# A change to a kernel

A Trainium2 kernel in Tile for eight cores. Each change is traced through the code before it is run; then its result is given, and at the end why.

## The inputs

From the reference program:

~~~python
kernel_name = 'mk_flamingo_gated_d1_seqx_r4_b375f2'
~~~

The reference program's inputs, by name, type and shape, before any split over the cores:

~~~text
x: bfloat16 [4, 512, 512]
ctx_1024: bfloat16 [4, 512, 256]
g_xattn: bfloat16 [1]
g_ffn: bfloat16 [1]
L0_xattn_in_proj_w: bfloat16 [512, 256]
L0_xattn_conv_w: bfloat16 [512, 4]
L0_xattn_conv_b: bfloat16 [512]
L0_xattn_x_proj_w: bfloat16 [48, 512]
L0_xattn_dt_proj_w: bfloat16 [512, 16]
L0_xattn_dt_proj_b: bfloat16 [512]
L0_xattn_A_log: bfloat16 [512, 16]
L0_xattn_D: bfloat16 [512]
L0_ffn_W1: bfloat16 [7, 512, 512]
L0_ffn_Wg: bfloat16 [7, 512, 512]
L0_ffn_W2: bfloat16 [7, 512, 512]
L0_ffn_Ws1: bfloat16 [512, 512]
L0_ffn_Wsg: bfloat16 [512, 512]
L0_ffn_Ws2: bfloat16 [512, 512]
L0_ffn_gate_w: bfloat16 [512, 7]
L0_ffn_gate_b: bfloat16 [7]
L0_ffn_biases: bfloat16 [7]
~~~

## The kernel

This version passes the check below. Parts that the changes do not touch are left out, as marked.

~~~python
import concourse.bass as bass
from concourse import mybir
from concourse.masks import make_identity
from concourse.kernels.custom_comms.mesh import tile_mesh_alltoall_device, tile_mesh_allgather_device
BF = mybir.dt.bfloat16
F32 = mybir.dt.float32
U32 = mybir.dt.uint32
I32 = mybir.dt.int32
ACT = mybir.ActivationFunctionType
ALU = mybir.AluOpType
AX = mybir.AxisListType
GROUPS = [list(range(8))]
B, L, DX, DM, NS, DR = 4, 512, 512, 256, 16, 16
NE = 7
CHUNKS = [(0, 256), (256, 256)]
# ... lines 16 to 19 left out
        "L0_xattn_dt_proj_w": ("core_a", None),
        "L0_xattn_dt_proj_b": ("core_a",),
        "L0_xattn_A_log": ("core_a", None),
        "L0_xattn_D": ("core_a",),
    }
def kernel(tc, ins, outs):
    nc = tc.nc
    out = outs[0]
    V, S, G, T = nc.vector, nc.scalar, nc.gpsimd, nc.tensor
    from contextlib import ExitStack
    with ExitStack() as es:
        const = es.enter_context(tc.sbuf_pool(name="const", bufs=1))
        work = es.enter_context(tc.sbuf_pool(name="work", bufs=2))
        dram = es.enter_context(tc.tile_pool(name="dram", bufs=1, space=bass.MemoryType.DRAM))
        psm = es.enter_context(tc.psum_pool(name="psm", bufs=1))
        ssm_sb = tc.sbuf_pool(name="ssm_sb", bufs=1)
        sp = ssm_sb.__enter__()
# ... lines 37 to 44 stand in the diff
        nc.sync.dma_start(out=cw_bf[:], in_=ins["L0_xattn_conv_w"][:, :].rearrange("(h p t) k -> p h t k", h=2, t=2))
        xp_sb = sp.tile([48, 512], BF, name="xp_sb")
        S.dma_start(out=xp_sb[:], in_=ins["L0_xattn_x_proj_w"][:, :])
        cb_row = sp.tile([128, 512], BF, name="cb_row")
        G.memset(cb_row[:], 0.0)
        nc.sync.dma_start(out=cb_row[0:1, :], in_=ins["L0_xattn_conv_b"][:].unsqueeze(0))
        dtw_sb = sp.tile([128, 2, DR], BF, name="dtw_sb")
        S.dma_start(out=dtw_sb[:], in_=ins["L0_xattn_dt_proj_w"][:, :].rearrange("(p t) r -> p t r", t=2))
        dtwT = sp.tile([DR + 1, 128, 2], BF, name="dtwT")
        nc.sync.dma_start(out=dtwT[DR:DR + 1, :, :].rearrange("o p t -> o (p t)"), in_=ins["L0_xattn_dt_proj_b"][:].unsqueeze(0))
        alog = sp.tile([128, 2, NS], BF, name="alog")
        S.dma_start(out=alog[:], in_=ins["L0_xattn_A_log"][:, :].rearrange("(p t) r -> p t r", t=2))
        bias_bc = const.tile([128, 8], BF, name="bias_bc")
        V.memset(bias_bc[:], -1e30)
        ident = const.tile([128, 128], BF, name="ident")
        make_identity(nc, ident[:])
        pidx_i = const.tile([128, 1], I32, name="pidx_i")
# ... lines 62 to 64 left out
        G.dma_start(out=bias_bc[:, 0:NE], in_=ins["L0_ffn_biases"][:].unsqueeze(0).broadcast_to([128, NE]))
        g_bf = const.tile([128, 2], BF, name="g_bf")
        G.dma_start(out=g_bf[:, 0:1], in_=ins["g_xattn"][:].unsqueeze(0).broadcast_to([128, 1]))
        G.dma_start(out=g_bf[:, 1:2], in_=ins["g_ffn"][:].unsqueeze(0).broadcast_to([128, 1]))
        D_bf = sp.tile([128, 2], BF, name="D_bf")
        G.dma_start(out=D_bf[:], in_=ins["L0_xattn_D"][:].rearrange("(p t) -> p t", t=2))
        gb_col = const.tile([NE, 1], BF, name="gb_col")
        G.dma_start(out=gb_col[:], in_=ins["L0_ffn_gate_b"][:].unsqueeze(1))
        gw_sb = sp.tile([128, 4, NE], BF, name="gw_sb")
        G.dma_start(out=gw_sb[:], in_=ins["L0_ffn_gate_w"][:, :].rearrange("(k p) e -> p k e", p=128))
        xflat = ins["x"][:, :, :].rearrange("b l d -> (b l) d")
        z_sb = sp.tile([128, 2, 512], BF, name="z_sb")
        nc.sync.dma_start(out=z_sb[:], in_=xflat[bass.ds((pid % 4) * 512 + (pid // 4) * 256, 256), :].rearrange("(p t) d -> p t d", t=2))
        xt_sb = []
        for c, (l0, Lc) in enumerate(CHUNKS):
# ... lines 80 to 84 left out
        w1s, wgs, w2s = [None] * 8, [None] * 8, [None] * 8
# ... lines 86 to 93 left out
        def load_all_weights():
# ... lines 95 to 97 left out
        ssm_ps = tc.psum_pool(name="ssm_ps", bufs=1)
        sps = ssm_ps.__enter__()
        def misc(shape, name, dt=F32, bufs=2):
            return psm.tile(shape, dt, name=name, tag="misc", bufs=bufs)
        mhalf = const.tile([128, 1], F32, name="mhalf")
        V.memset(mhalf[:], -0.5)
        halves = sp.tile([128, 256], BF, name="halves")
        G.memset(halves[:], 0.5)
        xpad = sp.tile([128, 4, 3 + 512], BF, name="xpad")
        V.memset(xpad[:, :, 0:3], 0.0)
        pidx = const.tile([128, 1], F32, name="pidx")
        V.tensor_copy(pidx[:], pidx_i[:])
        I4 = sp.tile([128, 128, 4], BF, name="I4")
        V.tensor_copy(I4[:], ident[:].unsqueeze(2).broadcast_to([128, 128, 4]))
        I16 = sp.tile([128, 128, NS], BF, name="I16")
        G.tensor_copy(I16[:], ident[:].unsqueeze(2).broadcast_to([128, 128, NS]))
        dtlo = []
        for c, (l0, Lc) in enumerate(CHUNKS):
# ... lines 116 to 121 stand in the diff
        for i in range(20):
            T.matmul(wps[:], warm[:], warm[:], start=True, stop=True)
        V.tensor_scalar(cw_bf[:], cw_bf[:], 0.5, None, op0=ALU.mult)
        diagcw = sp.tile([128, 4, 128, 4], BF, name="diagcw", tag="diag", bufs=1)
        def mk_diag(e):
            V.tensor_tensor(diagcw[:, e], I4[:], cw_bf[:, e // 2, e % 2, :].unsqueeze(1).broadcast_to([128, 128, 4]), op=ALU.mult)
        mk_diag(0)
        WT = sp.tile([128, 2, 4, 128], BF, name="WT")
        ctxT = sp.tile([128, 2, 512], BF, name="ctxT")
        for dk in range(2):
            pt = sps.tile([128, 4, 128], BF, name="ptw", tag="dbu", bufs=2)
            for e in range(4):
                T.transpose(pt[:, e, :], w_sb[:, e // 2, e % 2, dk * 128:(dk + 1) * 128], ident[:])
            (S.copy if dk else V.tensor_copy)(WT[:, dk], pt[:])
        for hl_ in range(2):
            pt = misc([128, 2, 2, 128], "pt", BF)
            for q in range(2):
                lt = hl_ * 2 + q
                for dk in range(2):
                    T.transpose(pt[:, dk, q, :], ctx_sb[:, lt, dk * 128:(dk + 1) * 128], ident[:])
# ... lines 142 to 150 stand in the diff
            xips[c, ep] = xp2
        def in_proj_ev(c, ep, cp):
            l0, Lc = CHUNKS[c]
            cp(xpad[:, ep * 2:ep * 2 + 2, 3 + l0:3 + l0 + Lc], xips[c, ep][:])
        zst, zrs = [], []
        def z_stats(t):
            st = work.tile([128, 6], F32, name="st")
# ... lines 158 to 171 stand in the diff
            xc = misc([128, 2, Lc], "xc")
            for q in range(2):
                e = ep * 2 + q
                for k in range(4):
                    T.matmul(xc[:, q, :], diagcw[:, e, :, k], xpad[:, e, l0 + k:l0 + k + Lc], start=(k == 0), stop=False)
                T.matmul(xc[:, q, :], cb_row[:, bass.ds((e // 2) * 256 + e % 2, 128, step=2)], halves[:, 0:Lc], start=False, stop=True)
            xcs[c, ep] = xc
        def conv_th(c, ep):
            xc = xcs[c, ep]
            th = work.tile([128, 2, CHUNKS[c][1]], BF, name="th")
            S.activation(th[:], xc[:], ACT.Tanh)
            xcs[c, ep] = xc, th
        def conv_u(c, ep):
            xc, th = xcs[c, ep]
            V.scalar_tensor_tensor(u[c][:, ep * 2:ep * 2 + 2, :], th[:], 1.0, xc[:], op0=ALU.add, op1=ALU.mult)
        for ep in range(2):
            in_proj_mm(0, ep)
            in_proj_ev(0, ep, S.copy if ep else V.tensor_copy)
        xpT = sp.tile([128, 4, 48], BF, name="xpT")
        xq = sps.tile([128, 4, 48], BF, name="xq", tag="y", bufs=1)
        for e in range(4):
            T.transpose(xq[:, e, :], xp_sb[:, bass.ds((e // 2) * 256 + e % 2, 128, step=2)], ident[0:48, 0:48])
        mk_diag(1)
        conv_mm(0, 0)
        An = sp.tile([128, 2, NS], F32, name="An")
        S.activation(An[:], alog[:], ACT.Exp)
        tg = const.tile([128, 2], F32, name="tg")
        S.activation(tg[:], g_bf[:], ACT.Tanh)
        conv_th(0, 0)
        mk_diag(2)
        mk_diag(3)
        conv_mm(0, 1)
        conv_th(0, 1)
        S.preload_act_table_set("natural_log_exp_and_others")
        V.tensor_copy(xpT[:], xq[:])
# ... lines 207 to 222 stand in the diff
        def xproj_mm(c):
            l0, Lc = CHUNKS[c]
            xd = misc([48, Lc], "xd")
            for e in range(4):
                T.matmul(xd[:], xpT[:, e, :], u[c][:, e, :], start=(e == 0), stop=(e == 3))
            nq = Lc // 128
            bt = misc([128, nq, NS], "bt")
            for q in range(nq):
                for e in range(4):
# ... lines 232 to 238 stand in the diff
            cb_t = sp.tile([128, NS // 2, Lc], BF, name=f"cbc{c}_{i}", tag=f"cbc{(2 * c + i) % 3}", bufs=1)
            nc.sync.dma_start(out=cb_t[:], in_=crows[c][i * 8:(i + 1) * 8, :].unsqueeze(0).broadcast_to([128, NS // 2, Lc]))
            cbc[c].append(cb_t)
        def xproj_bc(c):
            l0, Lc = CHUNKS[c]
            nq = Lc // 128
            bt_sb = sp.tile([128, nq, NS], BF, name=f"BT{c}")
            S.copy(bt_sb[:], bts[c][:])
            BT.append(bt_sb)
            crow = sp.tile([48, Lc], BF, name=f"crow{c}")
            S.copy(crow[32:48, :], xds[c][32:48, :])
            crow_d = dram.tile([NS, Lc], BF, name=f"crow_d{c}")
            nc.sync.dma_start(out=crow_d[:], in_=crow[32:48, :])
            crows.append(crow_d)
            cbc.append([])
            for i in range(2 if c == 0 else 1):
                load_c(c, i)
        def own_u(c):
            o = sp.tile([128, 2, CHUNKS[c][1]], BF, name=f"uo{c}")
            V.tensor_copy(o[:], u[c][:, bass.ds(half_v * 2, 2), :])
            uo.append(o)
        delta, du, duT, dps, xms = [], [], [], [], []
        def dt_mm(c):
            l0, Lc = CHUNKS[c]
            dp = misc([128, 2, Lc], "dp")
            dps.append(dp)
            for t in range(2):
# ... lines 266 to 285 stand in the diff
        def duT_mm(c, t):
            nq = CHUNKS[c][1] // 128
            tp = misc([128, nq, 128], "tp", BF)
            for q in range(nq):
                T.transpose(tp[:, q, :], du[c][:, t, q * 128:(q + 1) * 128], ident[:])
            tps_[c, t] = tp
        def duT_ev(c, t, cp):
            cp(duT[c][:, :, t, :], tps_[c, t][:])
        def mk_a0(c):
            for t in range(2):
                a = sp.tile([128, NS], BF, name=f"a0_{c}_{t}")
                S.activation(a[:], An[:, t, :], ACT.Exp, scale=delta[c][:, t, 0:1])
                a0[c, t] = a
        db = []
        def alloc_db(c):
            db.append([sp.tile([128, 128, NS], BF, name=f"db{c}_{q}", **(dict(tag="diag", bufs=1) if (c, q) == (1, 0) else {})) for q in range(CHUNKS[c][1] // 128)])
        alloc_db(0)
        def mk_db(c, q, n0, n1, eng):
            eng.tensor_tensor(db[c][q][:, :, n0:n1], I16[:, :, n0:n1], BT[c][:, q, n0:n1].unsqueeze(1).broadcast_to([128, 128, n1 - n0]), op=ALU.mult)
        xproj_mm(0)
        V.tensor_scalar(An[:], An[:], -1.0, None, op0=ALU.mult)
        tgh = const.tile([128, 2], F32, name="tgh")
        V.tensor_scalar(tgh[:], tg[:], 0.5, None, op0=ALU.mult)
        xproj_dtlo(0)
        dt_mm(0)
# ... lines 311 to 321 stand in the diff
        duT_mm(0, 0)
# ... lines 323 to 335 stand in the diff
            S.activation(zt[:], zns[t][:], ACT.Tanh, scale=0.5)
# ... lines 337 to 361 stand in the diff
            for kt in range(4):
                T.transpose(gq[:, kt, :], gw_sb[:, kt, :], ident[:])
            gT = sp.tile([NE, 4, 128], BF, name="gT")
            S.copy(gT[:], gq[:])
            gp = misc([128, 4, NE], "gp")
            for kt in range(4):
                T.matmul(gp[:, kt, :], gT[:, kt, :], sel8[0:NE, 0:NE], start=True, stop=True)
            S.copy(gwp[:], gp[:])
        a0h = {}
        GN = 4
        NG = NS // GN
        groups = [(c, t, g) for c in range(len(CHUNKS)) for t in range(2) for g in range(NG)]
        dAs, pbs, hs, hcs, ys, sends, recvs = {}, {}, {}, {}, {}, {}, {}
# ... lines 375 to 382 stand in the diff
        def mk_dBu(i):
            c, t, g = groups[i]
            Lc = CHUNKS[c][1]
            nq, per_bank = Lc // 128, 512 // Lc
            pb = sps.tile([128, GN, Lc], F32, name="pb", tag="dbu", bufs=2)
            for j in range(GN // per_bank):
                n0 = g * GN + j * per_bank
                js = slice(j * per_bank, (j + 1) * per_bank)
                for q in range(nq):
                    T.matmul(pb[:, js, q * 128:(q + 1) * 128], duT[c][:, q, t, :], db[c][q][:, :, n0:n0 + per_bank].rearrange("p l n -> p n l"),
                             start=(q == 0), stop=(q == nq - 1 and not c), skip_group_check=True)
                if c:
                    T.matmul(pb[:, js, 0:1], ident[:], a0h[c, t][:, n0:n0 + per_bank].unsqueeze(2), start=False, stop=True, skip_group_check=True)
            pbs[i] = pb
        def scan(i):
            c, t, g = groups[i]
            h = sp.tile([128, GN, CHUNKS[c][1]], BF, name="h", bufs=6)
            V.tensor_tensor_scan(h[:].rearrange("p a b -> p (a b)"), dAs[i][:].rearrange("p a b -> p (a b)"),
                                 pbs[i][:].rearrange("p a b -> p (a b)"), 0.0, op0=ALU.mult, op1=ALU.add)
            hs[i] = h
        def mk_hc(i):
# ... lines 404 to 410 stand in the diff
            gs = slice(g * GN, (g + 1) * GN)
            if (c + 1, t) not in a0h:
                a0h[c + 1, t] = const.tile([128, NS], BF, name=f"a0h{c}_{t}")
            G.tensor_tensor(a0h[c + 1, t][:, gs], a0[c + 1, t][:, gs], hs[i][:, :, CHUNKS[c][1] - 1], op=ALU.mult)
        def mk_y(i):
            c, t, g = groups[i]
            Lc = CHUNKS[c][1]
            if g == 0:
                ys[c, t] = sps.tile([128, Lc], F32, name="y", tag="y", bufs=1)
                T.matmul(ys[c, t][:], diagD[:, t, :], uo[c][:, t, :], start=True, stop=False)
            for j in range(GN):
                T.matmul(ys[c, t][:], ident[:], hcs[i][:, j, :], start=False, stop=(g == NG - 1 and j == GN - 1))
        def mk_send(c, t):
            l0, Lc = CHUNKS[c]
            if t == 0:
                sends[c] = const.tile([128, 8, 2, Lc // 8], BF, name=f"send{c}")
            V.scalar_tensor_tensor(sends[c][:, :, t, :], ys[c, t][:].rearrange("p (s l) -> p s l", s=8), tgh[:, 0:1],
# ... lines 428 to 432 left out
        x1s, xnT, wbc, outp = {}, {}, {}, {}
        def route_steps(c):
            l0, Lc = CHUNKS[c]
            n = Lc // 8
            tk = 4 * n
            st_ = {}
            def r0():
                recv = recvs[c]
                rv = work.tile([128, 2, 2, 4, n], BF, name="rv")
                for h in range(2):
                    V.tensor_copy(rv[:, h], recv[:, h * 4:(h + 1) * 4].rearrange("p b t l -> p t b l"))
                xp_ = misc([tk, 512], "x1p")
                T.matmul(xp_[:], ident[0:tk, 0:tk], xt_sb[c][:], start=True, stop=False, skip_group_check=True)
                for kt in range(4):
                    T.matmul(xp_[:, bass.ds((kt // 2) * 256 + kt % 2, 128, step=2)], rv[:, kt // 2, kt % 2].rearrange("p b l -> p (b l)"), ident[:], start=False, stop=(kt == 3), skip_group_check=True)
                st_["xp"] = xp_
            def r1():
                st = work.tile([tk, 6], F32, name="st2")
                V.bn_stats(st[:], st_["xp"][:])
                x1 = const.tile([tk, 512], F32, name=f"x1{c}")
                S.copy(x1[:], st_["xp"][:])
                x1s[c] = x1
                st_["st"] = st
            def r2():
                mv = work.tile([tk, 2], F32, name="mv2")
                V.bn_aggr(mv[:], st_["st"][:])
                ve = work.tile([tk, 1], F32, name="ve")
                V.tensor_scalar(ve[:], mv[:, 1:2], 1e-5, None, op0=ALU.add)
# ... lines 461 to 469 stand in the diff
                st_["xnp"] = xnp
# ... lines 471 to 476 stand in the diff
                T.matmul(lg[:], gb_col[:].broadcast_to([NE, tk]), sel8[0:NE, 0:NE], start=False, stop=True)
                xnT[c] = xn
                st_["lg"] = lg
            def r5():
                lg = st_["lg"]
                mx = work.tile([tk, 1], F32, name="mx")
                V.tensor_reduce(mx[:], lg[:], axis=AX.X, op=ALU.max, negate=True)
                pe = work.tile([tk, 8], F32, name="pe")
                G.memset(pe[:], 0.0)
                ps_ = work.tile([tk, 1], F32, name="psx")
                S.activation(pe[:, 0:NE], lg[:], ACT.Exp, bias=mx[:], accum_out=ps_[:])
                st_["pe"], st_["ps"] = pe, ps_
            def r6():
                pe = st_["pe"]
                rp = work.tile([tk, 1], F32, name="rp")
                V.reciprocal(rp[:], st_["ps"][:])
                bi = work.tile([tk, 8], F32, name="bi")
                V.scalar_tensor_tensor(bi[:], pe[:], rp[:], bsort[0:tk, :], op0=ALU.mult, op1=ALU.add)
                b8 = work.tile([tk, 8], F32, name="b8")
                V.max(b8[:], bi[:])
                wm = work.tile([tk, 8], F32, name="wm")
                ws = work.tile([tk, 1], F32, name="ws")
                V.scalar_tensor_tensor(wm[:], bi[:], b8[:, 2:3], pe[:], op0=ALU.is_ge, op1=ALU.mult, accum_out=ws[:])
# ... lines 500 to 513 stand in the diff
                else:
                    outp[c] = sps.tile([tk, 512], F32, name=f"outp{c}", tag="y", bufs=1)
            return [r0, r1, r2, r3, r4, r5, r6]
# ... lines 517 to 544 stand in the diff
                T.matmul(outp[c][:], hids[c, s][:, ht, :], w2s[s][:, ht, :], start=(first and ht == 0), stop=False, skip_group_check=True)
        def finish(c, tail):
# ... lines 547 to 589 stand in the diff
            if 0 <= i + LB < n_g and i + LB >= 0:
# ... lines 591 to 599 stand in the diff
                c, t, g = groups[k]
                if g == NG - 1:
# ... lines 602 to 623 stand in the diff
        def optional(c, s):
            if s >= NE:
                return
            with tc.If(nact > s):
                ex_xw(c, s, V)
                ex_mm(c, s)
                ex_act(c, s)
                ex_dve(c, s)
                ex_w2(c, s, False)
                optional(c, s + 1)
        with tc.sbuf_pool(name="tail_sb", bufs=1) as tail:
            nact_s = nc.sync.value_load(nact_i[0:1, 0:1], min_val=3, max_val=7)
            for s in range(NR, NE):
                load_routed(s, tail, cond=nact_s > s, bounds_check="skip_entire_dma")
# ... lines 638 to 653 stand in the diff
        ssm_ps.__exit__(None, None, None)
~~~

## The check

Each version is built for the chip and then run in the instruction-level simulator with its race detector on. The run must end, and the outputs must be finite and agree with the reference within bounds. A version can fail by a data race, a semaphore race, a deadlock, NaN or inf, wrong values, a read of memory that it has not written, or a refusal by the build. The simulator fills memory that was never written with NaN and refuses most reads of bytes that still belong to an earlier tile. Tile gives a tile its slot at its first write; tiles of one tag take their slots in the order in which the code first writes them, while other ready work may be reordered; a deadlock over slots is found when the kernel is built. The race detector takes semaphore waits and drains, with what follows from them, as order. Queue order serves between TensorE's matmuls and transposes, except in the row-tile case below; on another engine it does not order a compute instruction's write after an earlier compute instruction's read, whatever the distance. It also counts as data races, when nothing orders them, two engines on one PSUM bank and 32-partition quadrant, reads included; two matmuls from different row tiles of one tiling mode into one bank and quadrant; and two Pool instructions in which different Q7 cores both read or both write the same 16 partitions, the cores being counted from each operand's start partition. A wait on an engine's compute instruction covers its earlier compute instructions. Most reads of SBUF or PSUM bytes last written under another tensor's name are refused, padding included.

## Change 1, to the kernel above

~~~diff
--- before.py
+++ after.py
@@ -37,8 +37,8 @@
         S.preload_act_table_set("exp_and_others")
         order = tc.manual_schedule()
         order.__enter__()
-        ctx_sb = sp.tile([128, 4, DM], BF, name="ctx_sb")
-        w_sb = sp.tile([128, 2, 2, DM], BF, name="w_sb")
+        ctx_sb = sp.tile([128, 4, DM], BF, name="ctx_sb", tag="cdl", bufs=1)
+        w_sb = sp.tile([128, 2, 2, DM], BF, name="w_sb", tag="wsz", bufs=1)
         nc.sync.dma_start(out=w_sb[:], in_=ins["L0_xattn_in_proj_w"][:, :].rearrange("(h p t) d -> p h t d", h=2, t=2))
         S.dma_start(out=ctx_sb[:], in_=ins["ctx_1024"][0].rearrange("(t p) d -> p t d", p=128))
         cw_bf = sp.tile([128, 2, 2, 4], BF, name="cw_bf")
@@ -116,6 +116,16 @@
             dl = sp.tile([DR + 1, Lc], BF, name=f"dtlo{c}")
             G.memset(dl[:], 1.0)
             dtlo.append(dl)
+        dA_bufs = []
+        for i in range(5):
+            d = sp.tile([128, 4, 256], F32, name=f"dA{i}")
+            G.memset(d[:, :, 0:1], 0.0)
+            dA_bufs.append(d)
+        diagD = sp.tile([128, 2, 128], BF, name="diagD")
+        Dv = sp.tile([128, 2], F32, name="Dv")
+        G.tensor_copy(Dv[:], D_bf[:])
+        for t in range(2):
+            G.tensor_scalar(diagD[:, t, :], ident[:], Dv[:, t:t + 1], None, op0=ALU.mult)
         warm = sp.tile([128, 128], BF, name="warm")
         V.memset(warm[:], 0.0)
         wps = misc([128, 128], "wps")
@@ -142,9 +152,9 @@
             (S.copy if hl_ else V.tensor_copy)(ctxT[:, :, hl_ * 256:hl_ * 256 + 256], pt[:].rearrange("p a b c -> p a (b c)"))
         u = [sp.tile([128, 4, Lc], BF, name=f"u{c}") for c, (l0, Lc) in enumerate(CHUNKS)]
         xips = {}
-        def in_proj_mm(c, ep):
-            l0, Lc = CHUNKS[c]
-            xp2 = sps.tile([128, 2, Lc], F32, name="xip", tag="dbu", bufs=2)
+        def in_proj_mm(c, ep, **kw):
+            l0, Lc = CHUNKS[c]
+            xp2 = sps.tile([128, 2, Lc], F32, name="xip", **(kw or dict(tag="dbu", bufs=2)))
             for q in range(2):
                 for dk in range(2):
                     T.matmul(xp2[:, q, :], WT[:, dk, ep * 2 + q, :], ctxT[:, dk, l0:l0 + Lc], start=(dk == 0), stop=(dk == 1))
@@ -158,14 +168,25 @@
             V.bn_stats(st[:], z_sb[:, t, :])
             zst.append(st)
         def z_rstd():
+            mvs, ves = [], []
             for t in range(2):
-                mv = work.tile([128, 2], F32, name="mv")
-                V.bn_aggr(mv[:], zst[t][:])
-                ve = work.tile([128, 1], F32, name="zve")
-                V.tensor_scalar(ve[:], mv[:, 1:2], 1e-5, None, op0=ALU.add)
+                mvs.append(work.tile([128, 2], F32, name="mv"))
+                ves.append(work.tile([128, 1], F32, name="zve"))
+            for t in range(2):
+                V.bn_aggr(mvs[t][:], zst[t][:])
+            V.max(bsort[:], bias_bc[:])
+            for t in range(2):
+                V.tensor_scalar(ves[t][:], mvs[t][:, 1:2], 1e-5, None, op0=ALU.add)
+            for t in range(2):
                 rs = work.tile([128, 1], F32, name="rs")
-                G.tensor_tensor(rs[:], ve[:], mhalf[:], op=ALU.pow)
-                zrs.append((mv, rs))
+                G.tensor_tensor(rs[:], ves[t][:], mhalf[:], op=ALU.pow)
+                zrs.append((mvs[t], rs))
+            V.max_index(bidx[:], bsort[:], bias_bc[:])
+            V.tensor_scalar(thr[:], bsort[:, 2:3], -1.001, None, op0=ALU.add)
+            V.tensor_copy(bidx_f[:], bidx[:])
+            V.tensor_scalar(cand[:], bsort[:], thr[:], 0.0, op0=ALU.is_ge, op1=ALU.add, accum_out=nact_f[:])
+            V.tensor_scalar(sel8[:], bidx_f[0:8, :], pidx[0:8, :], None, op0=ALU.is_equal)
+            V.tensor_copy(nact_i[:], nact_f[:])
         xcs = {}
         def conv_mm(c, ep):
             l0, Lc = CHUNKS[c]
@@ -207,16 +228,22 @@
         dq = sps.tile([DR, 2, 128], BF, name="dq", tag="y", bufs=1)
         for t in range(2):
             T.transpose(dq[:, t, :], dtw_sb[:, t, :], ident[:])
-        for ep in range(2):
-            in_proj_mm(1, ep)
+        in_proj_mm(1, 0)
+        in_proj_ev(1, 0, S.copy)
         z_stats(0)
         conv_u(0, 0)
+        V.tensor_copy(dtwT[0:DR, :, :].rearrange("r p t -> r t p"), dq[:])
+        in_proj_mm(1, 1, tag="y", bufs=1)
         z_stats(1)
-        V.tensor_copy(dtwT[0:DR, :, :].rearrange("r p t -> r t p"), dq[:])
         conv_u(0, 1)
-        z_rstd()
         bsort = const.tile([128, 8], BF, name="bsort")
         bidx = const.tile([128, 8], U32, name="bidx")
+        thr = const.tile([128, 1], F32, name="thr")
+        cand = const.tile([128, 8], F32, name="cand")
+        nact_f = const.tile([128, 1], F32, name="nact_f")
+        nact_i = const.tile([128, 1], I32, name="nact_i")
+        bidx_f = const.tile([128, 8], F32, name="bidx_f")
+        sel8 = const.tile([8, 8], BF, name="sel8")
         uo, cbc, BT = [], [], []
         a0 = {}
         xds, bts = {}, {}
@@ -232,7 +259,7 @@
                     T.matmul(bt[:, q, :], u[c][:, e, q * 128:(q + 1) * 128], xpT[:, e, 16:32], start=(e == 0), stop=(e == 3))
             xds[c], bts[c] = xd, bt
         def xproj_dtlo(c):
-            V.tensor_copy(dtlo[c][0:DR, :], xds[c][0:DR, :])
+            (S.copy if c else V.tensor_copy)(dtlo[c][0:DR, :], xds[c][0:DR, :])
         crows = []
         def load_c(c, i):
             Lc = CHUNKS[c][1]
@@ -266,20 +293,18 @@
                 T.matmul(dp[:, t, :], dtwT[:, :, t], dtlo[c][:], start=True, stop=True)
         def dt_clamp(c):
             l0, Lc = CHUNKS[c]
-            xm = sp.tile([128, 2, Lc], F32, name=f"delta{c}")
+            xm = sp.tile([128, 2, Lc], F32, name=f"delta{c}", **(dict(tag="cdl", bufs=1) if c else {}))
             xms.append(xm)
             delta.append(xm)
-            for t in range(2):
-                V.tensor_scalar(xm[:, t, :], dps[c][:, t, :], 30.0, None, op0=ALU.min)
             du.append(sp.tile([128, 2, Lc], BF, name=f"du{c}"))
             duT.append(sp.tile([128, Lc // 128, 2, 128], BF, name=f"duT{c}"))
         def soft_act(c):
             for t in range(2):
-                S.activation(xms[c][:, t, :], xms[c][:, t, :], ACT.Exp)
-            for t in range(2):
+                S.activation(xms[c][:, t, :], dps[c][:, t, :], ACT.Abs)
+                S.activation(xms[c][:, t, :], xms[c][:, t, :], ACT.Exp, scale=-1.0)
                 S.activation(xms[c][:, t, :], xms[c][:, t, :], ACT.Ln, bias=1.0)
         def soft_max(c, t):
-            V.tensor_tensor(delta[c][:, t, :], dps[c][:, t, :], xms[c][:, t, :], op=ALU.max)
+            V.scalar_tensor_tensor(delta[c][:, t, :], dps[c][:, t, :], 0.0, xms[c][:, t, :], op0=ALU.max, op1=ALU.add)
         def mk_du(c, t, eng):
             eng.tensor_tensor(du[c][:, t, :], delta[c][:, t, :], uo[c][:, t, :], op=ALU.mult)
         tps_ = {}
@@ -311,11 +336,10 @@
         xproj_bc(0)
         own_u(0)
         dt_clamp(0)
-        in_proj_ev(1, 0, S.copy)
+        z_rstd()
         for g in range(4):
             mk_db(0, 1, 4 * g, 4 * g + 4, G)
         mk_db(0, 0, 0, 4, V)
-        in_proj_ev(1, 1, V.tensor_copy)
         soft_act(0)
         soft_max(0, 0)
         mk_du(0, 0, V)
@@ -323,13 +347,14 @@
         soft_max(0, 1)
         duT_ev(0, 0, V.tensor_copy)
         mk_du(0, 1, V)
-        duT_mm(0, 1)
-        sz = sp.tile([128, 2, 512], BF, name="sz")
+        sz = sp.tile([128, 2, 512], BF, name="sz", tag="wsz", bufs=1)
         zns, zts = [], []
         def sz_norm(t):
             mv, rs = zrs[t]
+            nb = work.tile([128, 1], F32, name="nb")
+            V.scalar_tensor_tensor(nb[:], mv[:, 0:1], -1.0, rs[:], op0=ALU.mult, op1=ALU.mult)
             zn = work.tile([128, 512], BF, name="zn")
-            V.tensor_scalar(zn[:], z_sb[:, t, :], mv[:, 0:1], rs[:], op0=ALU.subtract, op1=ALU.mult)
+            S.activation(zn[:], z_sb[:, t, :], ACT.Identity, scale=rs[:], bias=nb[:])
             zns.append(zn)
         def sz_th(t):
             zt = work.tile([128, 512], BF, name="zt")
@@ -337,25 +362,6 @@
             zts.append(zt)
         def sz_mul(t):
             V.scalar_tensor_tensor(sz[:, t, :], zts[t][:], 1.0, zns[t][:], op0=ALU.add, op1=ALU.mult)
-        diagD = sp.tile([128, 2, 128], BF, name="diagD")
-        def make_route_consts():
-            Dv = const.tile([128, 2], F32, name="Dv")
-            G.tensor_copy(Dv[:], D_bf[:])
-            for t in range(2):
-                G.tensor_scalar(diagD[:, t, :], ident[:], Dv[:, t:t + 1], None, op0=ALU.mult)
-        make_route_consts()
-        thr = const.tile([128, 1], F32, name="thr")
-        cand = const.tile([128, 8], F32, name="cand")
-        nact_f = const.tile([128, 1], F32, name="nact_f")
-        nact_i = const.tile([128, 1], I32, name="nact_i")
-        bidx_f = const.tile([128, 8], F32, name="bidx_f")
-        sel8 = const.tile([8, 8], BF, name="sel8")
-        def make_order():
-            V.tensor_scalar(thr[:], bsort[:, 2:3], -1.001, None, op0=ALU.add)
-            V.tensor_scalar(cand[:], bsort[:], thr[:], 0.0, op0=ALU.is_ge, op1=ALU.add, accum_out=nact_f[:])
-            V.tensor_copy(nact_i[:], nact_f[:])
-            V.tensor_copy(bidx_f[:], bidx[:])
-            V.tensor_scalar(sel8[:], bidx_f[0:8, :], pidx[0:8, :], None, op0=ALU.is_equal)
         gwp = const.tile([128, 4, NE], BF, name="gwp")
         def make_gate():
             gq = misc([NE, 4, 128], "gq", BF)
@@ -375,8 +381,7 @@
         def mk_dA(i):
             c, t, g = groups[i]
             Lc = CHUNKS[c][1]
-            dA = sp.tile([128, GN, Lc], F32, name="dA", bufs=5)
-            G.memset(dA[:, :, 0:1], 0.0)
+            dA = dA_bufs[i % 5]
             for j in range(GN):
                 S.activation(dA[:, j, 1:Lc], delta[c][:, t, 1:Lc], ACT.Exp, scale=An[:, t, g * GN + j:g * GN + j + 1])
             dAs[i] = dA
@@ -404,7 +409,7 @@
             c, t, g = groups[i]
             gs = slice(g * GN, (g + 1) * GN)
             hc = sp.tile([128, GN, CHUNKS[c][1]], BF, name="hc", bufs=3)
-            G.tensor_tensor(hc[:], hs[i][:], cbc[c][g * GN // 8][:, (g * GN) % 8:(g * GN) % 8 + GN, :], op=ALU.mult)
+            (V if i == len(groups) - 1 else G).tensor_tensor(hc[:], hs[i][:], cbc[c][g * GN // 8][:, (g * GN) % 8:(g * GN) % 8 + GN, :], op=ALU.mult)
             hcs[i] = hc
         def carry(i):
             c, t, g = groups[i]
@@ -461,9 +466,14 @@
                 r = work.tile([tk, 1], F32, name="r")
                 G.tensor_tensor(r[:], ve[:], mhalf[0:tk, 0:1], op=ALU.pow)
                 st_["mv"], st_["r"] = mv, r
-            def r3():
-                xr = work.tile([tk, 512], BF, name="xr")
-                V.tensor_scalar(xr[:], x1s[c][:], st_["mv"][:, 0:1], st_["r"][:], op0=ALU.subtract, op1=ALU.mult)
+            def r3(part=None):
+                if part is not True:
+                    xr = work.tile([tk, 512], BF, name="xr")
+                    V.tensor_scalar(xr[:], x1s[c][:], st_["mv"][:, 0:1], st_["r"][:], op0=ALU.subtract, op1=ALU.mult)
+                    st_["xr"] = xr
+                    if part is False:
+                        return
+                xr = st_["xr"]
                 xnp = misc([128, 4, tk], "xnp", BF)
                 for kt in range(4):
                     T.transpose(xnp[:, kt, :], xr[:, kt * 128:(kt + 1) * 128], ident[0:tk, 0:tk])
@@ -471,6 +481,9 @@
             def r4():
                 xn = const.tile([128, 4, tk], BF, name=f"xnT{c}")
                 S.copy(xn[:], st_["xnp"][:])
+                xw = const.tile([128, 4, tk], BF, name=f"xw{c}7", bufs=1)
+                S.activation(xw[:], st_["xnp"][:], ACT.Copy, scale=tgh[:, 1:2])
+                xws[c, 7] = xw
                 lg = misc([tk, NE], "lg")
                 for kt in range(4):
                     T.matmul(lg[:], xn[:, kt, :], gwp[:, kt, :], start=(kt == 0), stop=False)
@@ -500,14 +513,13 @@
                 V.reciprocal(ws[:], ws[:])
                 wf = work.tile([tk, 8], BF, name="wf")
                 V.tensor_scalar(wf[:], wm[:], ws[:], tgh[0:tk, 1:2], op0=ALU.mult, op1=ALU.mult)
-                V.tensor_copy(wf[:, 7:8], tgh[0:tk, 1:2])
                 wb = const.tile([128, 8, tk], BF, name=f"wbc{c}")
-                for q in (1, 0):
+                for q in (0, 1):
                     wbp = misc([128, 4, tk], "wbp")
-                    for j in range(4):
+                    for j in range(4 - q):
                         s = q * 4 + j
                         T.matmul(wbp[:, j, :], wf[:, s:s + 1].broadcast_to([tk, 128]), ident[0:tk, 0:tk], start=True, stop=True)
-                    S.copy(wb[:, q * 4:(q + 1) * 4, :], wbp[:])
+                    S.copy(wb[:, q * 4:q * 4 + 4 - q, :], wbp[:, 0:4 - q, :])
                 wbc[c] = wb
                 if c == 0:
                     outp[c] = psm.tile([tk, 512], F32, name=f"outp{c}", tag=f"outp{c}", bufs=1)
@@ -517,28 +529,34 @@
         xws, hpss, ths, hids = {}, {}, {}, {}
         def ex_xw(c, s, eng):
             tk = CHUNKS[c][1] // 2
-            xw = const.tile([128, 4, tk], BF, name="xw", tag="xw", bufs=2)
+            xw = const.tile([128, 4, tk], BF, name="xw", tag="xw", bufs=3)
             eng.tensor_tensor(xw[:], xnT[c][:], wbc[c][:, s, :].unsqueeze(1).broadcast_to([128, 4, tk]), op=ALU.mult)
             xws[c, s] = xw
-        def ex_mm(c, s):
+        def ex_mm(c, s, i=None):
             tk = CHUNKS[c][1] // 2
-            hps = sps.tile([128, 2, 4, tk], F32, name="hps", tag="dbu", bufs=2)
-            for i, (w, xx) in enumerate(((w1s, xnT[c]), (wgs, xws[c, s]))):
+            if not i:
+                if (c, s) == (1, 7):
+                    hpss[c, s] = [misc([128, 4, tk], f"hps_{q}")[:] for q in range(2)]
+                else:
+                    hp = sps.tile([128, 2, 4, tk], F32, name="hps", tag="dbu", bufs=2)
+                    hpss[c, s] = [hp[:, q] for q in range(2)]
+            hps = hpss[c, s]
+            for i_ in ((0, 1) if i is None else (i,)):
+                w, xx = ((w1s, xnT[c]), (wgs, xws.get((c, s))))[i_]
                 for ht in range(4):
                     for kt in range(4):
-                        T.matmul(hps[:, i, ht, :], w[s][:, kt, ht * 128:(ht + 1) * 128], xx[:, kt, :], start=(kt == 0), stop=(kt == 3))
-            hpss[c, s] = hps
+                        T.matmul(hps[i_][:, ht, :], w[s][:, kt, ht * 128:(ht + 1) * 128], xx[:, kt, :], start=(kt == 0), stop=(kt == 3))
         def ex_act(c, s):
             tk = CHUNKS[c][1] // 2
-            th = const.tile([128, 4, tk], BF, name="eth", tag="eth", bufs=2)
-            S.activation(th[:], hpss[c, s][:, 0], ACT.Tanh, scale=0.5)
+            th = const.tile([128, 4, tk], BF, name="eth", **(dict(tag="eth17", bufs=1) if (c, s) == (1, 7) else dict(tag="eth", bufs=2)))
+            S.activation(th[:], hpss[c, s][0], ACT.Tanh, scale=0.5)
             ths[c, s] = th
         def ex_dve(c, s):
             tk = CHUNKS[c][1] // 2
             sl = const.tile([128, 4, tk], BF, name="esl", tag="esl", bufs=2)
-            V.scalar_tensor_tensor(sl[:], ths[c, s][:], 1.0, hpss[c, s][:, 0], op0=ALU.add, op1=ALU.mult)
+            V.scalar_tensor_tensor(sl[:], ths[c, s][:], 1.0, hpss[c, s][0], op0=ALU.add, op1=ALU.mult)
             hid = const.tile([128, 4, tk], BF, name="hid", tag="hid", bufs=2)
-            V.tensor_tensor(hid[:], sl[:], hpss[c, s][:, 1], op=ALU.mult)
+            V.tensor_tensor(hid[:], sl[:], hpss[c, s][1], op=ALU.mult)
             hids[c, s] = hid
         def ex_w2(c, s, first):
             for ht in range(4):
@@ -547,43 +565,44 @@
             l0, Lc = CHUNKS[c]
             n = Lc // 8
             tk = 4 * n
-            ob = tail.tile([tk, 512], BF, name=f"ob{c}")
-            V.tensor_tensor(ob[:], outp[c][:], x1s[c][:], op=ALU.add)
-            ev = tail.tile([tk, 8, 512], BF, name=f"every{c}")
-            tile_mesh_allgather_device(tc, ev[:], ob[:], "R p f -> S p R f", replica_groups=GROUPS)
-            for b in range(4):
-                eng = nc.sync if b % 2 else nc.scalar
-                eng.dma_start(out=out[b, l0:l0 + Lc, :].rearrange("(r j) d -> j r d", r=8), in_=ev[b * n:(b + 1) * n])
-        def sort_bias():
-            V.max_with_indices(bsort[:], bidx[:], bias_bc[:])
-            make_order()
+            for q in range(2):
+                qs = slice(q * 256, (q + 1) * 256)
+                ob = tail.tile([tk, 256], BF, name=f"ob{c}_{q}")
+                V.tensor_tensor(ob[:], outp[c][:, qs], x1s[c][:, qs], op=ALU.add)
+                ev = tail.tile([tk, 8, 256], BF, name=f"every{c}_{q}")
+                tile_mesh_allgather_device(tc, ev[:], ob[:], "R p f -> S p R f", replica_groups=GROUPS)
+                for b in range(4):
+                    eng = nc.sync if b % 2 else nc.scalar
+                    eng.dma_start(out=out[b, l0:l0 + Lc, qs].rearrange("(r j) d -> j r d", r=8), in_=ev[b * n:(b + 1) * n])
         R0, R1 = route_steps(0), route_steps(1)
         L0 = [7] + list(range(NR))
         extra = {
-            -1: [lambda: duT_ev(0, 1, S.copy), lambda: mk_db(0, 0, 4, 8, V)],
-            0: [lambda: mk_db(0, 0, 8, 16, V), lambda: conv_mm(1, 0), lambda: S.preload_act_table_set("exp_and_others"), lambda: conv_th(1, 0),
-                lambda: sz_norm(0), sort_bias, load_all_weights],
-            1: [lambda: conv_u(1, 0), lambda: sz_norm(1), lambda: conv_mm(1, 1), lambda: conv_th(1, 1), lambda: sz_th(0), lambda: sz_th(1),
+            -1: [lambda: duT_mm(0, 1), lambda: mk_db(0, 0, 4, 8, V), lambda: duT_ev(0, 1, S.copy)],
+            0: [lambda: mk_db(0, 0, 8, 16, V), lambda: in_proj_ev(1, 1, S.copy), lambda: conv_mm(1, 0), lambda: S.preload_act_table_set("exp_and_others"),
+                lambda: conv_th(1, 0), lambda: sz_norm(0), lambda: sz_norm(1), load_all_weights],
+            1: [lambda: conv_u(1, 0), lambda: conv_mm(1, 1), lambda: conv_th(1, 1), lambda: sz_th(0), lambda: sz_th(1),
                 lambda: S.preload_act_table_set("natural_log_exp_and_others")],
             2: [lambda: conv_u(1, 1), lambda: xproj_mm(1), lambda: sz_mul(0)],
-            3: [lambda: xproj_dtlo(1), lambda: dt_mm(1), lambda: xproj_bc(1), lambda: own_u(1), lambda: sz_mul(1)],
-            4: [lambda: dt_clamp(1), lambda: soft_act(1)],
-            5: [lambda: soft_max(1, 0), lambda: mk_du(1, 0, V), lambda: duT_mm(1, 0), lambda: soft_max(1, 1), lambda: mk_du(1, 1, V), lambda: duT_mm(1, 1),
-                lambda: duT_ev(1, 0, S.copy), lambda: duT_ev(1, 1, S.copy), lambda: mk_a0(1), lambda: S.preload_act_table_set("exp_and_others"),
-                lambda: [carry(j) for j in range(6)]],
-            6: [lambda: load_c(1, 1), lambda: alloc_db(1), lambda: mk_db(1, 0, 0, 8, V), lambda: mk_db(1, 1, 0, 8, V)],
+            3: [lambda: xproj_dtlo(1), lambda: xproj_bc(1), lambda: dt_mm(1), lambda: own_u(1), lambda: sz_mul(1)],
+            4: [lambda: dt_clamp(1), lambda: soft_act(1), lambda: alloc_db(1), lambda: mk_db(1, 1, 0, 8, V)],
+            5: [lambda: soft_max(1, 0), lambda: mk_du(1, 0, G), lambda: soft_max(1, 1), lambda: mk_du(1, 1, G), lambda: mk_a0(1),
+                lambda: S.preload_act_table_set("exp_and_others"), lambda: [carry(j) for j in range(6)]],
+            6: [lambda: duT_mm(1, 0), lambda: duT_mm(1, 1), lambda: duT_ev(1, 0, S.copy), lambda: duT_ev(1, 1, S.copy), lambda: load_c(1, 1),
+                lambda: mk_db(1, 0, 0, 8, V)],
             7: [lambda: mk_db(1, 0, 8, 16, V), lambda: mk_db(1, 1, 8, 16, V)],
             8: [make_gate],
-            11: [R0[0]],
-            12: [R0[1], R0[2]],
-            13: [R0[3], R0[4]],
-            14: [R0[5]],
-            15: [R0[6], lambda: ex_xw(0, 7, V), lambda: ex_mm(0, 7)],
+            10: [R0[0]],
+            11: [R0[1], R0[2]],
+            12: [R0[3], R0[4]],
+            13: [R0[5]],
+            14: [R0[6]],
+            15: [lambda: ex_xw(0, 0, V), lambda: ex_mm(0, 7, 0)],
+            16: [lambda: ex_act(0, 7)],
         }
         LA, LB, LY = 3, 1, 2
         n_g = len(groups)
         nA = 0
-        for i in range(-LA, n_g + LY + 1):
+        for i in range(-LA, n_g + LY):
             while nA < n_g and nA <= i + LA and groups[nA][0] < len(delta) and (groups[nA][0] == 0 or i >= 6):
                 mk_dA(nA)
                 nA += 1
@@ -591,9 +610,6 @@
                 mk_dBu(i + LB)
             if 0 <= i < n_g:
                 scan(i)
-                mk_hc(i)
-                if groups[i][0] + 1 < len(CHUNKS) and (groups[i][0] + 1, groups[i][1]) in a0:
-                    carry(i)
             k = i - LY
             if 0 <= k < n_g:
                 mk_y(k)
@@ -602,22 +618,49 @@
                     mk_send(c, t)
                     if t == 1:
                         a2a(c)
+            if 0 <= i < n_g:
+                mk_hc(i)
+                if groups[i][0] + 1 < len(CHUNKS) and (groups[i][0] + 1, groups[i][1]) in a0:
+                    carry(i)
             for f in extra.get(i, ()):
                 f()
-        moe = [(0, s) for s in L0]
-        ins_ = {1: [R1[0]], 2: [R1[1], R1[2]], 3: [R1[3], R1[4]], 4: [R1[5], R1[6]]}
-        for j, (c, s) in enumerate(moe):
-            if j:
-                ex_mm(c, s)
-            if j + 1 < len(moe):
-                ex_xw(c, moe[j + 1][1], V if j == 0 else G)
-            ex_act(c, s)
-            ex_dve(c, s)
-            if j:
-                ex_w2(c, moe[j - 1][1], j == 1)
-            for f in ins_.get(j, ()):
-                f()
-        ex_w2(0, L0[-1], False)
+        r0, r1, r2, r3, r4, r5, r6 = R1
+        ex_mm(0, 7, 1)
+        ex_xw(0, 1, G)
+        ex_mm(0, 0, 0)
+        ex_mm(0, 0, 1)
+        ex_act(0, 0)
+        ex_dve(0, 7)
+        ex_xw(0, 2, G)
+        ex_w2(0, 7, True)
+        ex_dve(0, 0)
+        r0()
+        ex_mm(0, 1, 0)
+        ex_mm(0, 1, 1)
+        ex_act(0, 1)
+        ex_w2(0, 0, False)
+        r1()
+        r2()
+        ex_dve(0, 1)
+        ex_xw(0, 3, G)
+        ex_mm(0, 2, 0)
+        ex_mm(0, 2, 1)
+        ex_act(0, 2)
+        r3(False)
+        ex_w2(0, 1, False)
+        r3(True)
+        r4()
+        ex_dve(0, 2)
+        ex_mm(0, 3, 0)
+        ex_mm(0, 3, 1)
+        r5()
+        ex_act(0, 3)
+        ex_w2(0, 2, False)
+        r6()
+        ex_mm(1, 7, 0)
+        ex_dve(0, 3)
+        ex_act(1, 7)
+        ex_w2(0, 3, False)
         order.__exit__(None, None, None)
         nact = nc.values_load(nact_i[0:1, 0:1], min_val=3, max_val=7)
         ssm_sb.__exit__(None, None, None)
@@ -638,16 +681,16 @@
             optional(0, NR)
             finish(0, tail)
             with tc.manual_schedule():
-                moe = [(1, s) for s in L0]
-                ex_xw(1, moe[0][1], V)
-                for j, (c, s) in enumerate(moe):
-                    ex_mm(c, s)
-                    if j + 1 < len(moe):
-                        ex_xw(c, moe[j + 1][1], V if j == 0 else G)
-                    ex_act(c, s)
-                    ex_dve(c, s)
+                ex_xw(1, 0, V)
+                ex_mm(1, 7, 1)
+                for j, s in enumerate(L0):
                     if j:
-                        ex_w2(c, moe[j - 1][1], j == 1)
+                        ex_mm(1, s)
+                        ex_act(1, s)
+                        ex_w2(1, L0[j - 1], j == 1)
+                    ex_dve(1, s)
+                    if j + 2 < len(L0):
+                        ex_xw(1, L0[j + 2], G)
                 ex_w2(1, L0[-1], False)
             optional(1, NR)
             finish(1, tail)
~~~

### Trace

1. Hunks in order.
 - `ctx_sb` gets tag `cdl` and `w_sb` tag `wsz`.
 - Five fixed `dA{i}` tiles, `diagD` and `Dv` are built early on Pool.
 - `in_proj_mm` can take another PSUM tag.
 - `z_rstd` absorbs the bias sort and order constants.
 - `in_proj_mm(1, 1)` moves to tag `y`.
 - `xproj_dtlo(1)` goes to ScalarE.
 - Softplus is rewritten, with `delta1` in tag `cdl`.
 - `sz` goes in tag `wsz`, and `sz_norm` becomes Identity with scale and bias.
 - `mk_dA` uses `dA_bufs[i % 5]`; the last `hc` is on VectorE.
 - `r3` is split, `r4` makes `xw{c}7`, and `r6` drops column 7.
 - `ex_mm` is split by half, and (1,7) uses two `misc` banks.
 - `finish` gathers in two halves; `extra`, the loop and the MoE order are rearranged.

2. Tag reuse. `ctx_sb` has 4*256*2 = 2048 B and `delta1` 2*256*4 = 2048 B. `w_sb` has 2*2*256*2 = 2048 B and `sz` 2*512*2 = 2048 B. The transposes that read `ctx_sb` and `w_sb` all come before `in_proj_mm(0, 0)`. `delta1` is first written by the Abs at trip 4, and `sz` by `sz_mul(0)` at trip 2. Every old read precedes the new first write.

3. Does column 0 of a `dA` tile survive reuse? The memset writes `d[:, :, 0:1]`, and ScalarE only writes `dA[:, j, 1:Lc]` with Lc = 256 for both chunks. The scan reads all 256 columns, each written under the same name. Group 5 takes `dA0` after scan(0): `mk_dA(5)` is issued at trip 2. At trip 6, groups 8 and 9 take `dA3` and `dA4`, last read by scan(3) and scan(4). These tiles no longer rotate, so Tile's access history orders the overwrite, not slot release. Closed.

4. PSUM budget. `misc` has 2 banks, `outp0` 1, `y` 1, and `dbu` two slots of 4*256*4 = 4096 B, so 4 banks: 8 in all, unchanged. `xip` for (1,1) is 2*256*4 = 2048 B, one bank, so it fits `y`.

5. Order on `y`: `xq`, `dq`, `xip`(1,1), then the y sums, then `outp1`. `xq` is copied to `xpT` before the `dq` transposes. `dq` is now copied to `dtwT` before `in_proj_mm(1, 1, tag="y", bufs=1)`. `in_proj_ev(1, 1, S.copy)` at trip 0 frees `xip` before `mk_y(0)` at trip 2. The evacuation does not depend on a later `y` user, so no cycle arises. `conv_mm(1, 1)`, which needs those channels, is at trip 1. `in_proj_ev(1, 0)` writes columns 259 to 514, while chunk 0 convolution reads at most column 258.

6. Could the two `misc` slots deadlock with `dp` held through `soft_max`? For chunk 0: `xd`, `bt`, `dp`, `tp`(0,0), `tp`(0,1), `xc`(1,0). `tp`(0,0) takes the slot freed by `xproj_bc(0)`. `tp`(0,1) comes at trip -1, after `soft_max(0, 1)`. For chunk 1, trip 3 runs `xproj_dtlo` and `xproj_bc` before `dt_mm`, so both old tiles are read before `dp` is written. At trip 6 the two `tp` tiles need `xd`'s slot and `dp`'s slot, and `soft_max(1, 1)` was at trip 5. Closed.

7. Softplus. Abs gives |x| from PSUM, Exp with scale -1 gives e^-|x|, and Ln with bias 1 gives log(1+e^-|x|). Then `op0=ALU.max, op1=ALU.add` gives max(x,0) plus that, the exact identity, with no overflow. The one PSUM input of the VectorE instruction is legal. The Trainium skill's ScalarE page lists abs as filler in every set, and the natural-log set holds exp and ln.

8. `z_rstd` is called after `bsort`, `thr`, `sel8` and the others are created, so no name is unbound. `mvs`, `ves`, `rs` and `nb` each use two tiles in a pool of two. The new bias -mean*rstd with scale rstd equals the old subtraction and product. `V.max` then `max_index` splits the former combined call, with the same values and indices.

9. Scan loop. `mk_dBu(8)` at trip 7 needs `db`(1,1) columns 0 to 3 (trip 4), `db`(1,0) (trip 6), `duT`(1,0) (trip 6) and `a0h[1,0]` (carries at trip 5). `mk_dBu(10)` at trip 9 needs columns 8 to 11, written at trip 7. `db1_0` reuses `diagcw`'s 4096 B; its last reader is `conv_mm(1, 1)` at trip 1. `h` has six slots, and carry(0) to carry(5) are issued at trip 5, before scan(6) takes slot 0. `load_c(1, 1)` reuses `cbc0_0`, whose last reader is `mk_hc(5)`, issued before trip 6.
 With `mk_y` moved ahead of `mk_hc`, `mk_y(i-2)` still follows `mk_hc(i-2)`, and three `hc` slots suffice. Trip 17 is the last and does `mk_y(15)`, so shortening the range drops only an empty trip. Pool `mk_du(1, ...)` has SBUF operands, all from partition 0.

10. Is column 7 of `wbc` read unwritten? `r6` now writes slots 0 to 6: `4 - q` matmuls, and the copy takes `wbp[:, 0:4 - q, :]`. Expert 7 takes `xws[c, 7]` from `r4`, and no `ex_xw` call remains for s = 7. The Copy with a per-partition scale `tgh[:, 1:2]` equals the former product, apart from rounding.

11. NR's line is left out. The old `ins_` had key 4, so the old list had at least five entries, which gives NR of at least 4; the new sequence covers 0 to 3 and agrees with NR = 4.

12. MoE PSUM. `ex_mm(0, 7, 0)` at trip 15 takes `pb`14's slot after scan(14); `ex_mm(0, 0, 0)` takes `pb`15's. `ex_mm(0, 1, 0)` needs (0,7) released, and `ex_dve(0, 7)` is issued earlier. Each half of `hps` is 4*128*4 = 2048 B, its own bank, so ScalarE reading half 0 and TensorE writing half 1 do not share a bank. `xw`(0,3) takes the third-oldest slot; (0,0) is consumed by `ex_mm(0, 0, 1)`.

13. (1,7) across the conditional blocks. `hps_0` and `hps_1` follow both `wbp` tiles in `misc`. `hps_0` is written in `ex_mm(1, 7, 0)`, `hps_1` only in the second manual section. Nothing in `optional` or the printed `finish` allocates `misc`. `eth17` has its own `const` slot, so `ths[1, 7]` is not overwritten by optional experts. In the last loop, expert L0[j+2] is scaled at j and used at j+2; expert 0 comes from `ex_xw(1, 0, V)`.

14. `r3(False)` stores `xr` and returns; `r3(True)` reads it; the plain call does both. `finish` covers columns 0 to 255 and 256 to 511, and its `ev` tiles total 4*4096 B against 2*8192 B. The inside of the gather is not printed; four calls differ from two only in count and width.

15. No step reached a fault. The riskiest new access is the read of `hps_0` and `eth17` after the `If` blocks; separate `misc` slots and `tag="eth17", bufs=1` close it. What remains open is unprinted gather code. The forecast is a pass.

Verdict before the run: it passes the check (chance of passing: 77 in 100).

### Result

The version passed the check.

## Why change 1 passed

A near version deadlocked:

~~~text
concourse.bass_interp.DeadlockException: Deadlock detected!
Tile hps_1382 (needed by I-1379, BassTileConditionalBlock from kernel.py::666) is waiting for a slot of tag 'dbu' of pool 'ssm_ps' (bufs=2); only 1 of that tag's slots is held (by hps_1279), but this control-flow block can't start until as many are free as its body uses.
If the tiles on a line above must be live at the same time, raise bufs= for their tag or give some of them another tag.
Core 0, ins I-1518, InstTensorTensor from kernel.py::567 deadlocked waiting for instruction I-1516, InstMatmult from kernel.py::559 to complete in instruction I-1518
[cut]
~~~

From that version to this one (the hunks that bear on the fault; 3 others are left out):

~~~diff
--- before.py
+++ after.py
@@ -482,5 +482,5 @@
                 xn = const.tile([128, 4, tk], BF, name=f"xnT{c}")
                 S.copy(xn[:], st_["xnp"][:])
-                xw = const.tile([128, 4, tk], BF, name="xw", tag="xw", bufs=3)
+                xw = const.tile([128, 4, tk], BF, name=f"xw{c}7", bufs=1)
                 S.activation(xw[:], st_["xnp"][:], ACT.Copy, scale=tgh[:, 1:2])
                 xws[c, 7] = xw
@@ -536,5 +536,9 @@
             tk = CHUNKS[c][1] // 2
             if not i:
-                hpss[c, s] = sps.tile([128, 2, 4, tk], F32, name="hps", tag="dbu", bufs=2)
+                if (c, s) == (1, 7):
+                    hpss[c, s] = [misc([128, 4, tk], f"hps_{q}")[:] for q in range(2)]
+                else:
+                    hp = sps.tile([128, 2, 4, tk], F32, name="hps", tag="dbu", bufs=2)
+                    hpss[c, s] = [hp[:, q] for q in range(2)]
             hps = hpss[c, s]
             for i_ in ((0, 1) if i is None else (i,)):
@@ -542,16 +546,16 @@
                 for ht in range(4):
                     for kt in range(4):
-                        T.matmul(hps[:, i_, ht, :], w[s][:, kt, ht * 128:(ht + 1) * 128], xx[:, kt, :], start=(kt == 0), stop=(kt == 3))
+                        T.matmul(hps[i_][:, ht, :], w[s][:, kt, ht * 128:(ht + 1) * 128], xx[:, kt, :], start=(kt == 0), stop=(kt == 3))
         def ex_act(c, s):
             tk = CHUNKS[c][1] // 2
-            th = const.tile([128, 4, tk], BF, name="eth", tag="eth", bufs=2)
-            S.activation(th[:], hpss[c, s][:, 0], ACT.Tanh, scale=0.5)
+            th = const.tile([128, 4, tk], BF, name="eth", **(dict(tag="eth17", bufs=1) if (c, s) == (1, 7) else dict(tag="eth", bufs=2)))
+            S.activation(th[:], hpss[c, s][0], ACT.Tanh, scale=0.5)
             ths[c, s] = th
         def ex_dve(c, s):
             tk = CHUNKS[c][1] // 2
             sl = const.tile([128, 4, tk], BF, name="esl", tag="esl", bufs=2)
-            V.scalar_tensor_tensor(sl[:], ths[c, s][:], 1.0, hpss[c, s][:, 0], op0=ALU.add, op1=ALU.mult)
+            V.scalar_tensor_tensor(sl[:], ths[c, s][:], 1.0, hpss[c, s][0], op0=ALU.add, op1=ALU.mult)
             hid = const.tile([128, 4, tk], BF, name="hid", tag="hid", bufs=2)
-            V.tensor_tensor(hid[:], sl[:], hpss[c, s][:, 1], op=ALU.mult)
+            V.tensor_tensor(hid[:], sl[:], hpss[c, s][1], op=ALU.mult)
             hids[c, s] = hid
         def ex_w2(c, s, first):
~~~

The riskiest place is the half-finished expert (1,7). `ex_mm(1, 7, 0)` and `ex_act(1, 7)` run before `optional(0, NR)`, while `ex_mm(1, 7, 1)` and its `ex_dve` run after it. Its PSUM and its `eth` tile therefore stay live across the `tc.If` block.

In the near version, (1,7) took its `hps` from tag `dbu` with `bufs=2`. Each optional expert also takes a `dbu` tile for its `hps`. The message states the deciding rule: the block "can't start until as many are free as its body uses". One slot was held by `hps_1279`. That is the (1,7) tile, since every chunk 0 `hps` written before the block has its last reader, an `ex_dve`, before the block too. That tile is released only after its last reader, `ex_dve(1, 7)`, whose `esl` and `hid` tiles take their slots after the block's tiles of those tags, so the wait closes a cycle.

The passing version takes `[misc([128, 4, tk], f"hps_{q}")[:] for q in range(2)]` for (1,7). The printed body of `optional` uses no `misc`, so both `dbu` slots can be free.

The next hunk gives its tanh output `tag="eth17", bufs=1`. The block also draws on the two-slot `eth` tag, and `ex_dve(1, 7)` reads the tanh afterwards. Likewise `xw{c}7` keeps (1,7)'s scaled input, read after the block, out of the rotating `xw` tag. The message names only `dbu`; that `eth` and `xw` would have blocked alone is likely, not run. The shared `cdl` and `wsz` slots likely pay for the added SBUF.

On a chip. No chip run of this version is shown, and a pass in the simulator leaves that open.

The trace in hindsight. The forecast was right. Step 13 decided it: it places (1,7) in `misc` and `eth17` and notes that `optional` takes no `misc`. It argues from overwriting ("`ths[1, 7]` is not overwritten") and does not state the rule that, as the message puts it for tag `dbu`, this block "can't start until as many are free as its body uses"; the near run supplies that rule. `xw17`, which also crosses the block, is missed there.

Step 12 is false in "third-oldest slot": `xw`(0,3) takes the slot of (0,0), the oldest of three.

Step 11 rests on the left-out NR line, and step 14 on the unprinted gather; the pass settles both for the check.

To carry over. When an expert is begun before a conditional block and finished after it, list every tile live across the block and check that each tag the block's body uses still has as many free slots as the body needs.
